# Cross-attention output projection regrouped into 128-token chunks, with a shared attention-output tile per four batches and residual rows reloaded from DRAM

A Trainium2 kernel in Tile, reviewed for correctness before it was run.

## The reference

~~~python
import numpy as np
import jax
import jax.numpy as jnp
def _softmax(x, axis=-1):
    return jax.nn.softmax(x, axis=axis)
def _gelu(x):
    return jax.nn.gelu(x, approximate=True)
def _silu(x):
    return jax.nn.silu(x)
def _sigmoid(x):
    return jax.nn.sigmoid(x)
def _layernorm(x, axis=-1, eps=1e-05):
    m = jnp.mean(x, axis=axis, keepdims=True)
    v = jnp.var(x, axis=axis, keepdims=True)
    return (x - m) / jnp.sqrt(v + eps)
def _scatter_add(tgt, idx, src, axis=0):
    return tgt.at[idx].add(src)
def _segment_sum(src, seg, n):
    return jax.ops.segment_sum(src, seg, n)
kernel_name = 'mk_pixart_seq_d1_seqx_r2_87c654'
def setup_inputs(seed: int=0):
    np.random.seed(seed)
    _w = jnp.asarray
    def _rec_inputs():
        import jax
        import jax.numpy as jnp
        _rk = jax.random.key(seed)
        x = -0.0002928 + 1 * jax.random.normal(jax.random.fold_in(_rk, 1), (16, 224, 512), jnp.float32)
        _lenS = 224 - jax.random.randint(jax.random.fold_in(_rk, 7), (16,), 0, max(1, 224 // 4) + 1, jnp.int32)
        _lenS2 = 750 - jax.random.randint(jax.random.fold_in(_rk, 8), (16,), 0, max(1, 750 // 4) + 1, jnp.int32)
        cond_1024 = 0.0061147 + 1.02565 * jax.random.normal(jax.random.fold_in(_rk, 11), (16, 512), jnp.float32)
        _ctx_1024P = jax.random.normal(jax.random.fold_in(_rk, 12), (16, 16, 512), jnp.float32)
        _ctx_1024c = jax.random.dirichlet(jax.random.fold_in(_rk, 512), 0.3 * jnp.ones((16,), jnp.float32), (16, 750))
        _ctx_1024t = jnp.einsum('bsk,bkd->bsd', _ctx_1024c, _ctx_1024P)
        _ctx_1024t = _ctx_1024t * jax.lax.rsqrt(jnp.mean(jnp.square(_ctx_1024t)) + 1e-12) * 0.953939
        ctx_1024 = -0.00265004 + 0.998804 * (_ctx_1024t + 0.3 * jax.random.normal(jax.random.fold_in(_rk, 612), (16, 750, 512), jnp.float32))
        return (x, cond_1024, ctx_1024)
    x, cond_1024, ctx_1024 = _rec_inputs()
    def _L0_xcond_setup():
        import jax, jax.numpy as jnp
        import numpy as np
        LN_EPS = 1e-06
        def _ln(x):
            mu = jnp.mean(x, axis=-1, keepdims=True)
            var = jnp.var(x, axis=-1, keepdims=True)
            return (x - mu) * jax.lax.rsqrt(var + LN_EPS)
        key = jax.random.key(seed)
        H, NH = (512, 16)
        B, N, S = (4, 512, 77)
        MLP = int(H * 4.0)
        ks = jax.random.split(key, 20)
        s = 1.0 / np.sqrt(H)
        return {'x': jax.random.normal(ks[0], (B, N, H), jnp.float32), 'c': jax.random.normal(ks[1], (B, H), jnp.float32), 'context': jax.random.normal(ks[2], (B, S, H), jnp.float32), 'W_mod': jax.random.normal(ks[3], (H, 6 * H), jnp.float32) * s, 'b_mod': jnp.zeros((6 * H,), jnp.float32), 'W_qkv': jax.random.normal(ks[4], (H, 3 * H), jnp.float32) * s, 'b_qkv': jnp.zeros((3 * H,), jnp.float32), 'W_proj': jax.random.normal(ks[5], (H, H), jnp.float32) * s, 'b_proj': jnp.zeros((H,), jnp.float32), 'W_qc': jax.random.normal(ks[6], (H, H), jnp.float32) * s, 'b_qc': jnp.zeros((H,), jnp.float32), 'W_kvc': jax.random.normal(ks[7], (H, 2 * H), jnp.float32) * s, 'b_kvc': jnp.zeros((2 * H,), jnp.float32), 'W_cproj': jax.random.normal(ks[8], (H, H), jnp.float32) * s, 'b_cproj': jnp.zeros((H,), jnp.float32), 'W_mlp1': jax.random.normal(ks[9], (H, MLP), jnp.float32) * s, 'b_mlp1': jnp.zeros((MLP,), jnp.float32), 'W_mlp2': jax.random.normal(ks[10], (MLP, H), jnp.float32) * (1.0 / np.sqrt(MLP)), 'b_mlp2': jnp.zeros((H,), jnp.float32)}
    _L0_xcond_all = _L0_xcond_setup()
    _L0_xcond_in = {k: v for k, v in _L0_xcond_all.items() if k in ('W_mod', 'b_mod', 'W_qkv', 'b_qkv', 'W_proj', 'b_proj', 'W_qc', 'b_qc', 'W_kvc', 'b_kvc', 'W_cproj', 'b_cproj', 'W_mlp1', 'b_mlp1', 'W_mlp2', 'b_mlp2')}
    del _L0_xcond_all
    return {'x': x, 'cond_1024': cond_1024, 'ctx_1024': ctx_1024, 'L0_xcond_W_mod': _L0_xcond_in['W_mod'], 'L0_xcond_b_mod': _L0_xcond_in['b_mod'], 'L0_xcond_W_qkv': _L0_xcond_in['W_qkv'], 'L0_xcond_b_qkv': _L0_xcond_in['b_qkv'], 'L0_xcond_W_proj': _L0_xcond_in['W_proj'], 'L0_xcond_b_proj': _L0_xcond_in['b_proj'], 'L0_xcond_W_qc': _L0_xcond_in['W_qc'], 'L0_xcond_b_qc': _L0_xcond_in['b_qc'], 'L0_xcond_W_kvc': _L0_xcond_in['W_kvc'], 'L0_xcond_b_kvc': _L0_xcond_in['b_kvc'], 'L0_xcond_W_cproj': _L0_xcond_in['W_cproj'], 'L0_xcond_b_cproj': _L0_xcond_in['b_cproj'], 'L0_xcond_W_mlp1': _L0_xcond_in['W_mlp1'], 'L0_xcond_b_mlp1': _L0_xcond_in['b_mlp1'], 'L0_xcond_W_mlp2': _L0_xcond_in['W_mlp2'], 'L0_xcond_b_mlp2': _L0_xcond_in['b_mlp2']}
def reference(x, cond_1024, ctx_1024, L0_xcond_W_mod, L0_xcond_b_mod, L0_xcond_W_qkv, L0_xcond_b_qkv, L0_xcond_W_proj, L0_xcond_b_proj, L0_xcond_W_qc, L0_xcond_b_qc, L0_xcond_W_kvc, L0_xcond_b_kvc, L0_xcond_W_cproj, L0_xcond_b_cproj, L0_xcond_W_mlp1, L0_xcond_b_mlp1, L0_xcond_W_mlp2, L0_xcond_b_mlp2):
    import jax
    import jax.numpy as jnp
    def _L0_xcond_ref(x, c, context, W_mod, b_mod, W_qkv, b_qkv, W_proj, b_proj, W_qc, b_qc, W_kvc, b_kvc, W_cproj, b_cproj, W_mlp1, b_mlp1, W_mlp2, b_mlp2):
        import jax, jax.numpy as jnp
        import numpy as np
        LN_EPS = 1e-06
        def _ln(x):
            mu = jnp.mean(x, axis=-1, keepdims=True)
            var = jnp.var(x, axis=-1, keepdims=True)
            return (x - mu) * jax.lax.rsqrt(var + LN_EPS)
        B, N, H = x.shape
        NH = 16
        hd = H // NH
        scale = hd ** (-0.5)
        c_proj = jax.nn.silu(c) @ W_mod + b_mod
        shift_a, scale_a, gate_a, shift_m, scale_m, gate_m = jnp.split(c_proj, 6, axis=-1)
        def modulate(t, shift, sc):
            return t * (1 + sc[:, None]) + shift[:, None]
        x_norm = modulate(_ln(x), shift_a, scale_a)
        qkv = x_norm @ W_qkv + b_qkv
        q, k, v = jnp.split(qkv, 3, axis=-1)
        q = q.reshape(B, N, NH, hd).transpose(0, 2, 1, 3)
        k = k.reshape(B, N, NH, hd).transpose(0, 2, 1, 3)
        v = v.reshape(B, N, NH, hd).transpose(0, 2, 1, 3)
        attn_w = jax.nn.softmax(jnp.einsum('bhqd,bhkd->bhqk', q, k) * scale, axis=-1)
        attn_out = jnp.einsum('bhqk,bhkd->bhqd', attn_w, v)
        attn_out = attn_out.transpose(0, 2, 1, 3).reshape(B, N, H)
        attn_out = attn_out @ W_proj + b_proj
        x = x + gate_a[:, None] * attn_out
        S = context.shape[1]
        q_c = _ln(x) @ W_qc + b_qc
        kv_c = _ln(context) @ W_kvc + b_kvc
        k_c, v_c = jnp.split(kv_c, 2, axis=-1)
        q_c = q_c.reshape(B, N, NH, hd).transpose(0, 2, 1, 3)
        k_c = k_c.reshape(B, S, NH, hd).transpose(0, 2, 1, 3)
        v_c = v_c.reshape(B, S, NH, hd).transpose(0, 2, 1, 3)
        c_attn_w = jax.nn.softmax(jnp.einsum('bhqd,bhsd->bhqs', q_c, k_c) * scale, axis=-1)
        c_attn_out = jnp.einsum('bhqs,bhsd->bhqd', c_attn_w, v_c)
        c_attn_out = c_attn_out.transpose(0, 2, 1, 3).reshape(B, N, H)
        c_attn_out = c_attn_out @ W_cproj + b_cproj
        x = x + c_attn_out
        x_norm2 = modulate(_ln(x), shift_m, scale_m)
        h = jax.nn.gelu(x_norm2 @ W_mlp1 + b_mlp1)
        h = h @ W_mlp2 + b_mlp2
        x = x + gate_m[:, None] * h
        return x
    x = _L0_xcond_ref(x, cond_1024, ctx_1024, L0_xcond_W_mod, L0_xcond_b_mod, L0_xcond_W_qkv, L0_xcond_b_qkv, L0_xcond_W_proj, L0_xcond_b_proj, L0_xcond_W_qc, L0_xcond_b_qc, L0_xcond_W_kvc, L0_xcond_b_kvc, L0_xcond_W_cproj, L0_xcond_b_cproj, L0_xcond_W_mlp1, L0_xcond_b_mlp1, L0_xcond_W_mlp2, L0_xcond_b_mlp2)
    return x
_drawn_inputs = setup_inputs
def setup_inputs(seed=0):
    import zlib
    import numpy as np
    out = dict(_drawn_inputs(seed))
    spreads = {'L0_xcond_b_mod': (0.0, 0.1),
     'L0_xcond_b_qkv': (0.0, 0.1),
     'L0_xcond_b_proj': (0.0, 0.1),
     'L0_xcond_b_qc': (0.0, 0.571),
     'L0_xcond_b_kvc': (0.0, 0.1),
     'L0_xcond_b_cproj': (0.0, 0.1),
     'L0_xcond_b_mlp1': (0.0, 0.1),
     'L0_xcond_b_mlp2': (0.0, 0.1)}
    factors = {}
    for name, (base, spread) in spreads.items():
        noise = np.random.default_rng([zlib.crc32(name.encode()), seed]).standard_normal(out[name].shape)
        drawn = base * np.exp(spread * noise) if base else spread * noise
        out[name] = jnp.asarray(drawn.astype(out[name].dtype))
    for name, factor in factors.items():
        out[name] = (out[name] * factor).astype(out[name].dtype)
    return out
~~~

## The kernel before

This version passed the check below.

Parts that the change does not touch are left out, as marked.

~~~python
from contextlib import ExitStack
import concourse.bass as bass
import concourse.tile as tile
from concourse import mybir
from concourse.masks import make_identity
from concourse._compat import with_exitstack
F32 = mybir.dt.float32
BF16 = mybir.dt.bfloat16
AF = mybir.ActivationFunctionType
ALU = mybir.AluOpType
AX = mybir.AxisListType
PSUM = bass.MemoryType.PSUM
EPS = 1e-6
class Ordered:
    class Engine:
        def __init__(self, tc, engine):
            self.tc, self.engine = tc, engine
        def __getattr__(self, name):
            f = getattr(self.engine, name)
            return lambda *args, **kw: self.tc.keep_in_program_order(f(*args, **kw))
    def __init__(self, tc):
        nc = tc.nc
# ... lines 23 to 49 left out
):
    nc = Ordered(tc)
    B, N, H = x.shape
    S = context.shape[1]
    MLP = w_mlp1.shape[1]
    P = 128
    NH = 16
    HD = H // NH
    KC = H // P
    NF = MLP // P
    HG = P // HD
    TP = 112
    TC = N // TP
    CP = 125
    CC = S // CP
    CH = CC // 2
    RG = 64
    PB = 2
    NP = B // PB
    PT = PB * TC
    HS = CH * CP
    PN = PB * N
    GB = 4
    GR = GB * N
    GT = 512
    NG = B * N // GT
    GC = GT // P
    HT = GT // 2
    NW = MLP // H
    NT = 3
    SCALE = float(HD) ** -0.5
    assert TC == 2 and N == TC * TP and S == CC * CP and PN <= 512 and TC * N <= 512
    const = ctx.enter_context(tc.tile_pool(name="const", bufs=1))
    small = ctx.enter_context(tc.tile_pool(name="small", bufs=4))
    dram = ctx.enter_context(tc.tile_pool(name="dram", bufs=1, space=bass.MemoryType.DRAM))
    ident = const.tile([P, P], F32, name="ident")
    make_identity(tc.nc, ident)
    eps = const.tile([P, 1], F32, name="eps")
    nc.gpsimd.memset(eps, EPS)
    neghalf = const.tile([P, 4], F32, name="neghalf")
    nc.gpsimd.memset(neghalf, -0.5)
    ones = const.tile([P, P], F32, name="ones")
    nc.gpsimd.memset(ones, 1.0)
    ident16 = const.tile([P, P], BF16, name="ident16")
    nc.vector.tensor_copy(ident16, ident)
    ones16 = const.tile([P, P], BF16, name="ones16")
    nc.gpsimd.memset(ones16, 1.0)
    nms = []
    for i in range(3):
        t = const.tile([TP, TC, HG, HD], BF16, name=f"nm{i}")
        nc.gpsimd.memset(t, 0.0)
        nms.append(t)
    def split_max(nm, m):
        r = small.tile(list(m.shape), F32, name="rest")
# ... lines 104 to 112 left out
    brow = const.tile([nbias, P], F32, name="brow")
    bcol = const.tile([P, nbias], F32, name="bcol")
    def bias_rows(pool, vec, rows, name):
        t = pool.tile([rows, vec.shape[0]], F32, name=name, bufs=1)
        nc.scalar.dma_start(out=t, in_=vec.partition_broadcast(rows))
        return t
    mod_t = const.tile([P, 4 * KC, B], F32, name="mod_t")
    i_shift_a, i_scale_a, i_shift_m, i_scale_m = 0, KC, 2 * KC, 3 * KC
    x_self = [dram.tile([TP, TC, H], F32, name=f"x_self{b}") for b in range(B)]
    x_cross = [dram.tile([GR, H], F32, name=f"x_cross{q}") for q in range(B // GB)]
    gate_d = [dram.tile([B, H], F32, name=f"gate_d{i}") for i in range(2)]
    def load_x(pool, src, bufs):
        t = pool.tile([TP, TC, H], F32, name="x", bufs=bufs)
# ... lines 126 to 129 left out
    def load_w(pool, w, name, bufs=1):
        kc = w.shape[0] // P
        t = pool.tile([P, kc, w.shape[1]], F32, name=name, bufs=bufs)
# ... lines 133 to 135 left out
    class Norm:
        def __init__(self, outs, ins, rows):
            self.outs, self.ins, self.rows = outs, ins, rows
            self.mv = small.tile([P, 4, 2], F32, name="mv", bufs=6)
        def stats(self, i):
            r = self.rows
            st = small.tile([P, 6], F32, name="stats")
            nc.vector.bn_stats(st[:r], self.ins[i])
            nc.vector.bn_aggr(self.mv[:r, i, :], st[:r])
        def apply(self):
            r, n = self.rows, len(self.ins)
            rstd = small.tile([P, 4], F32, name="rstd")
            nb = small.tile([P, 4], F32, name="nb")
# ... lines 149 to 161 left out
    def gate_rows(pool, which, lo, n, bufs):
        g = pool.tile([n, H], F32, name="gate", bufs=bufs)
# ... lines 164 to 170 left out
    def add_to_x(pool, ps, x_ap, bias, gate):
        r = ps.shape[0]
        t = pool.tile([r, H], F32, name="upd", bufs=2)
# ... lines 174 to 176 left out
        nc.gpsimd.tensor_tensor(x_ap, x_ap, t, ALU.add)
    def project_heads(ps, a_t, w, lo):
        for g in range(KC):
            mm(ps[:TP, :H], a_t[g][:, lo : lo + TP], w[:, g, :], start=(g == 0), stop=(g == KC - 1))
# ... lines 181 to 183 left out
    ws = self_pools.enter_context(tc.tile_pool(name="w_self", bufs=1))
    sa = self_pools.enter_context(tc.tile_pool(name="sa", bufs=3))
    mod_pool = ExitStack()
    mp = mod_pool.enter_context(tc.tile_pool(name="mod", bufs=2, side="right"))
    attention_psum = ExitStack()
    ps_s = attention_psum.enter_context(tc.tile_pool(name="at_s", bufs=1, space=PSUM))
    ps_mm = attention_psum.enter_context(tc.tile_pool(name="at_mm", bufs=3, space=PSUM))
    ps_o = attention_psum.enter_context(tc.tile_pool(name="at_o", bufs=1, space=PSUM))
# ... lines 192 to 195 left out
    c_in = mp.tile([B, H], F32, name="c_in", bufs=1)
# ... lines 197 to 202 left out
    c_act = mp.tile([B, H], F32, name="c_act", bufs=1)
# ... lines 204 to 207 left out
    bg = mp.tile([B, 2, H], F32, name="bg", bufs=1)
# ... lines 209 to 211 left out
    c_t = mp.tile([P, KC, B], F32, name="c_t", bufs=1)
    ps = ps_mm.tile([P, 512], F32, name="mm")
# ... lines 214 to 216 left out
    bqc = const.tile([P, KC], F32, name="bqc")
    def make_columns():
        ps = ps_mm.tile([P, 512], F32, name="mm")
        turn(ps[:, :nbias], brow, ident[:nbias, :nbias])
        nc.vector.tensor_copy(bcol, ps[:, :nbias])
        for i in (1, 4):
            sl = bcol[:, o_mod + i * KC : o_mod + (i + 1) * KC]
            nc.vector.tensor_scalar(sl, sl, 1.0, None, ALU.add)
        nc.vector.tensor_scalar(bqc, bcol[:, o_qc : o_qc + KC], SCALE, None, ALU.mult)
    def part_rows(i):
        ps = ps_mm.tile([P, 512], F32, name="mm")
        for k in range(KC):
            mm(ps[:B, :H], c_t[:, k, :], w_part[i][:, k, :], start=(k == 0), stop=(k == KC - 1))
        if i % 3 < 2:
            r = mp.tile([B, H], F32, name="part", bufs=2)
            nc.scalar.copy(r, ps[:B, :H])
            return r
        return ps
    def finish_part(i, ps):
        if i % 3 == 2:
            g = mp.tile([B, H], F32, name="gates", bufs=1)
            nc.vector.tensor_tensor(g, ps[:B, :H], bg[:, i // 3, :], ALU.add)
            nc.sync.dma_start(out=gate_d[i // 3], in_=g)
        else:
            slot = (i // 3) * 2 + i % 3
            rows, ps = ps, ps_mm.tile([P, 512], F32, name="mm")
            for m in range(KC):
                turn(ps[:, m * B : (m + 1) * B], rows[:, m * P : (m + 1) * P], ident[:B, :B])
            for m in range(KC):
                nc.vector.tensor_scalar(
                    mod_t[:, slot * KC + m, :], ps[:, m * B : (m + 1) * B],
                    bcol[:, o_mod + i * KC + m : o_mod + i * KC + m + 1], None, ALU.add,
                )
    def modulate(psum_ap, dst, b, k, i_shift, i_scale):
        nc.vector.tensor_scalar(
            dst, psum_ap, mod_t[:, i_scale + k, b : b + 1], mod_t[:, i_shift + k, b : b + 1],
            ALU.mult, ALU.add,
        )
    def transpose_pair(pool, psum, xn, p, i_shift, i_scale, k):
        ps = psum.tile([P, 512], F32, name="mm")
        for t in range(PT):
            turn(ps[:, t * TP : (t + 1) * TP], xn[t // TC][:, t % TC, k * P : (k + 1) * P], ident[:TP, :TP])
        xt = pool.tile([P, PN], F32, name="xt", bufs=2 * KC)
        for j in range(PB):
            modulate(ps[:, j * N : (j + 1) * N], xt[:, j * N : (j + 1) * N], PB * p + j, k, i_shift, i_scale)
        return xt
    def max_rows(pool, psum, nm):
        ps = psum.tile([P, 1024], BF16, name="mm")
        for c in range(TC):
            turn(ps[:, c * TP : (c + 1) * TP], nm[:, c].rearrange("p s d -> p (s d)"), ident16[:TP, :TP])
        row = pool.tile([P, N], BF16, name="mrow", bufs=2)
        nc.vector.tensor_copy(row, ps[:, :N])
        return row
    def weights_t(pool, psum, row, q_ap, k_ap, chunks, rows, bufs):
        st = psum.tile([P, HG, 512], F32, name="sc")
        n = len(chunks)
        for s in range(HG):
            mm(
                st[:rows, s, : n * N].rearrange("p (k t) -> p k t", k=n),
                ones16[s * HD : s * HD + NT, :rows],
                row[s * HD : s * HD + NT, :].unsqueeze(1).to_broadcast([NT, n, N]),
                start=True, stop=False,
            )
        for j, kc in enumerate(chunks):
            for s in range(HG):
                mm(
                    st[:rows, s, j * N : (j + 1) * N], k_ap(s, kc), q_ap(s),
                    start=False, stop=(j == n - 1),
                )
        pt = pool.tile([rows, HG, n * N], F32, name="pt", bufs=bufs)
        nc.scalar.activation(pt, st[:rows, :, : n * N], AF.Exp)
        return pt
    def values(o, pt, v_ap, chunks, rows, first):
        for j, kc in enumerate(chunks):
            for s in range(HG):
                mm(
                    o[s * HD : (s + 1) * HD, :N], v_ap(s, kc), pt[:, s, j * N : (j + 1) * N],
                    start=(first and j == 0), stop=False, skip_group_check=True,
                )
    def sums(o, pts, rows):
        for i, pt in enumerate(pts):
            for s in range(HG):
                mm(
                    o[s * HD : (s + 1) * HD, N : 2 * N], ones[:rows, :HD], pt[:, s, :],
                    start=False, stop=(i == len(pts) - 1), skip_group_check=True,
                )
    def normalize(pool, o, dst):
        nc.vector.reciprocal(dst, o[:, N : 2 * N])
        nc.vector.tensor_tensor(dst, o[:, :N], dst, ALU.mult)
    def value_bias(pool, psum, w, vec, o_v, name):
        t = bias_rows(pool, vec, TP, name)
        ps = psum.tile([P, 512], F32, name="mm")
        for g in range(KC):
            rep = small.tile([P, TP], F32, name="rep", bufs=2)
            nc.vector.tensor_copy(rep, bcol[:, o_v + g : o_v + g + 1].to_broadcast([P, TP]))
            mm(ps[:TP, :H], rep, w[:, g, :], start=(g == 0), stop=(g == KC - 1))
        nc.vector.tensor_tensor(t, ps[:TP, :H], t, ALU.add)
        return t
    def run(plan, key):
        for f in plan.pop(key, ()):
            f()
    def halves(products):
        parts = []
        def first():
            parts.append(products())
            next(parts[0])
        return first, lambda: next(parts[0], None)
    def whole(products):
        for _ in products:
            pass
# ... lines 327 to 329 left out
    def load_ctx(b, hf):
        for c in range(hf * CH, (hf + 1) * CH):
            t = cw["cx"].tile([CP, H], F32, name="cx")
            nc.sync.dma_start(out=t, in_=context[b, c * CP : (c + 1) * CP, :])
            cx[b, c] = t
        ts = [cx[b, c] for c in range(hf * CH, (hf + 1) * CH)]
# ... lines 336 to 339 left out
    def load_cross():
        mod_pool.close()
        cw["pool"] = p = cross_weights.enter_context(tc.tile_pool(name="w_cross", bufs=1, side="right"))
        cw["qc"] = load_w(p, w_qc, "wqc")
        cw["proj"] = load_w(p, w_cproj, "wcproj")
        cw["mx"] = cross_weights.enter_context(tc.tile_pool(name="mx", bufs=4, side="right"))
        p = context_pools.enter_context(tc.tile_pool(name="w_kv", bufs=1, side="right"))
        cw["k"], cw["v"] = (load_w(p, w_kvc[:, i * H : (i + 1) * H], f"wkvc{i}") for i in range(2))
        cw["cx"] = context_pools.enter_context(tc.tile_pool(name="cx", bufs=2 * CH, side="right"))
    if True:
        qk = {}
        vs = {}
        at = {}
        xts = {}
        xns = {}
        norms = {}
        gate = {}
        def project_qk(p, m):
            ps = ps_mm.tile([P, 512], F32, name="mm")
# ... lines 359 to 365 left out
            t = sa.tile([P, PN], F32, name="qk", bufs=6)
            bm = bcol[:, o_qkv + m : o_qkv + m + 1]
            if m < KC:
                nc.vector.tensor_scalar(t, ps[:, :PN], bm, SCALE, ALU.add, ALU.mult)
            else:
                nc.scalar.activation(t, ps[:, :PN], AF.Identity, bias=bm)
            qk[p, m] = t
        def project_v(p, c):
            ps = ps_mm.tile([P, 512], F32, name="mm")
# ... lines 375 to 379 left out
            t = sa.tile([TP, H], F32, name="v", bufs=2 * PT)
            nc.scalar.copy(t, ps[:TP, :H])
            vs[p, c] = t
        def fetch(p):
            for b in range(PB * p, PB * (p + 1)):
                xs[b] = load_x(sa, tokens(x, b), 6)
        def norm_begin(p):
            for b in range(PB * p, PB * (p + 1)):
                xns[b] = sa.tile([TP, TC, H], F32, name="xn", bufs=PB)
                norms[b] = Norm(
                    [xns[b][:, c, :] for c in range(TC)], [xs[b][:, c, :] for c in range(TC)], TP
                )
        def turn_x(p, k):
            xts.setdefault(p, []).append(
                transpose_pair(
                    sa, ps_mm, [xns[PB * p + j] for j in range(PB)], p, i_shift_a, i_scale_a, k
                )
            )
        def project(p, t):
            b, c = PB * p + t // TC, t % TC
            if c == 0:
                gate[b] = gate_rows(sa, 0, b * N, TP, 2)
            ps = ps_mm.tile([P, 512], F32, name="mm")
            yield from project_heads(ps, at[p], wproj, t * TP)
# ... lines 404 to 410 left out
        for p in range(NP):
# ... lines 412 to 441 left out
            if n < NP:
# ... lines 443 to 453 left out
                for t in range(PT):
                    at_slot(p, 5 + t // 2, t % 2, lambda n=n, t=t: project_v(n, t))
                at_slot(p, 7, 0, lambda n=n: whole(project_qk(n, 0)))
                at_slot(p, 7, 1, lambda n=n: whole(project_qk(n, KC)))
        def self_scores(p, g, j, nm):
            sc = ps_s.tile([P, HG, 512], F32, name="sc")
# ... lines 460 to 467 left out
            m = small.tile([TP, TC, HG], F32, name="m")
# ... lines 469 to 474 left out
        def self_weights(p, g, j, row):
            return weights_t(
                sa, ps_s, row,
                lambda s: qk[p, g][s * HD : (s + 1) * HD, j * N : (j + 1) * N],
                lambda s, kc: qk[p, KC + g][
# ... lines 480 to 483 left out
        def add_keys(pt):
            acc = sa.tile([TP, HG, N], F32, name="acc", bufs=1)
            nc.vector.tensor_tensor(acc, pt[:, :, :N], pt[:, :, N:], ALU.add)
            return acc
        def self_values(p, g, j, pt, acc):
            o = ps_o.tile([P, 512], F32, name="o")
# ... lines 490 to 493 left out
            sums(o, [acc], TP)
            if g == 0 and j == 0:
                at[p] = []
            if j == 0:
                at[p].append(sa.tile([P, PN], F32, name="at", bufs=2 * KC))
            return lambda: normalize(sa, o, at[p][g][:, j * N : (j + 1) * N])
        norm_begin(0)
        for j in range(PB):
            norms[j].all()
        rows = [part_rows(i) for i in range(2)]
        make_columns()
        for i in range(2):
            finish_part(i, rows[i])
        load_part(2)
        load_part(3)
        fetch(1)
        wproj = load_w(ws, w_proj, "wproj")
        for k in range(KC):
            turn_x(0, k)
        whole(project_qk(0, 0))
        whole(project_qk(0, KC))
        for t in range(PT):
            project_v(0, t)
        bproj = value_bias(sa, ps_mm, wproj, b_proj, o_qkv + 2 * KC, "bproj")
        units = [(p, g, j) for p in range(NP) for g in range(KC) for j in range(PB)]
        was = None
        finish = None
        for i, (p, g, j) in enumerate(units):
            u = g * PB + j
            nm = nms[i % 3]
            self_scores(p, g, j, nm)
            if finish:
                finish()
            run(plan, (p, u, 0))
            if was:
                pt = self_weights(*was, row)
            row = max_rows(sa, ps_mm, nm)
            if was:
                acc = add_keys(pt)
# ... lines 533 to 537 left out
            if left == 16:
                for hf in range(2):
                    load_ctx(0, hf)
                for c in range(TC):
                    first[c] = cw["mx"].tile([P, H], F32, name="mx")
                    nc.sync.dma_start(out=first[c][:TP], in_=x_self[0][:, c, :])
            if left in (10, 8):
                cnorms[0, left == 8].all()
# ... lines 546 to 550 left out
        for t in range(PT):
            whole(project(NP - 1, t))
        assert not plan
    self_pools.close()
# ... lines 555 to 557 left out
    def mlp_begin():
        context_pools.close()
        p = mlp_in.enter_context(tc.tile_pool(name="ml_in", bufs=1, side="right", reuse_waits="tile"))
# ... lines 561 to 563 left out
        mlp["h"][0] = p.tile([P, KC, GT], F32, name="h0")
    def mlp_weights(pool, name):
        i = len(mlp["w1"])
        mlp["w1"].append(load_w(pool, w_mlp1[:, i * H : (i + 1) * H], name))
    def combine(engine, a11, a12, a21, a22, s1, s2, s3, s4):
        engine.tensor_tensor(s1, a21, a22, ALU.add)
        engine.tensor_tensor(s3, a11, a21, ALU.subtract)
        engine.tensor_tensor(s2, s1, a11, ALU.subtract)
# ... lines 572 to 577 left out
    def mlp_sums(engine, pool, i):
        w = mlp["w1"][i]
        mlp["ws"][i] = ws = pool.tile([P, 3, 2, HT], F32, name=f"ws{i}", bufs=1)
# ... lines 581 to 585 left out
    def mlp_load(i):
        q, lo = divmod(i * P, GR)
        mx[i] = cw["mx"].tile([P, H], F32, name="mx")
        nc.sync.dma_start(out=mx[i], in_=x_cross[q][lo : lo + P, :])
    def mlp_norm(i):
        Norm([mx[i]], [mx[i]], P).all()
    def mlp_turn(psum, i):
        q, c = divmod(i, GC)
        if c == 0:
            mlp["xt"] = mlp["in"].tile([P, KC, GT], F32, name="mxt")
        xn = mx.pop(i)
        ps = psum.tile([P, 512], F32, name="mm")
        for k in range(KC):
            turn(ps[:, k * P : (k + 1) * P], xn[:, k * P : (k + 1) * P], ident)
        lo, hi = i * P, (i + 1) * P
        while lo < hi:
            b = lo // N
            to = min((b + 1) * N, hi)
            for k in range(KC):
                at = k * P - i * P
                modulate(
                    ps[:, at + lo : at + to], mlp["xt"][:, k, lo - q * GT : to - q * GT], b, k,
# ... lines 608 to 610 left out
    def mlp_turned(engine):
        mlp["tt"] = tt = mlp["in"].tile([P, 3, 2, HT], F32, name="tt")
# ... lines 613 to 623 left out
    class First:
# ... lines 625 to 634 left out
        def product(self, bank, p, begin):
            left, right = self.blocks[p]
            for r in range(2):
                for k in range(2):
                    mm(
                        bank[:, r * HT : (r + 1) * HT], left[:, k, r * P : (r + 1) * P], right[:, k, :],
                        start=(begin and r == 0 and k == 0), stop=(k == 1), skip_group_check=True,
                    )
        def part(self):
            return cw["mx"].tile([P, H], F32, name="mx")
# ... lines 645 to 651 left out
        def begin(self, a, c):
# ... lines 653 to 656 left out
            self.product(c, 2, True)
            nc.vector.tensor_tensor(self.p1, c, self.p1, ALU.add)
        def rest(self, b):
            a = self.a
# ... lines 661 to 667 left out
            self.product(a, 7, False)
            nc.vector.tensor_tensor(p5, a, p5, ALU.add)
            self.out(p5, 1, 1)
            self.product(b, 3, False)
            nc.vector.tensor_tensor(u2, b, u2, ALU.add)
            self.out(u2, 0, 1)
            self.product(a, 4, False)
            self.out(a, 1, 0)
    wqc, wcproj, wkc, wvc = cw["qc"], cw["proj"], cw["k"], cw["v"]
    cxt_pool = context_pools.enter_context(tc.tile_pool(name="cxt", bufs=3, side="right", reuse_waits="tile"))
    with tc.tile_pool(name="ca", bufs=2, reuse_waits="tile") as ca:
        xs = {}
        xns = {}
        cxt = {}
# ... lines 682 to 684 left out
        vt = {}
        at = {}
        norms = {}
        def turn_ctx(b, c):
            if c % CH == 0:
                cxt[b, c // CH] = cxt_pool.tile([P, KC, HS], F32, name="cxt")
            ps = ps_mm.tile([P, 512], F32, name="mm")
# ... lines 692 to 697 left out
        def project_k(b, m, hf):
            if hf == 0:
                kt[b, m] = ca.tile([P, S], F32, name="kt", bufs=2)
            ps = ps_mm.tile([P, 512], F32, name="mm")
# ... lines 702 to 706 left out
            nc.scalar.activation(
                kt[b, m][:, hf * HS : (hf + 1) * HS], ps[:, :HS], AF.Identity,
                bias=bcol[:, o_kvc + m : o_kvc + m + 1],
            )
        def project_v(b, c):
            vt[b, c] = ca.tile([CP, H], F32, name="vt", bufs=2 * CC)
            ps = ps_mm.tile([P, 512], F32, name="mm")
            lo = (c % CH) * CP
            for k in range(KC):
                mm(
                    ps[:CP, :H], cxt[b, c // CH][:, k, lo : lo + CP], wvc[:, k, :],
                    start=(k == 0), stop=(k == KC - 1),
                )
            nc.scalar.copy(vt[b, c], ps[:CP, :H])
        def fetch(b):
            xs[b] = load_x(ca, x_self[b], 3)
        def norm_begin(b):
            xns[b] = ca.tile([TP, TC, H], F32, name="xn", bufs=1)
            norms[b] = Norm(
                [xns[b][:, c, :] for c in range(TC)], [xs[b][:, c, :] for c in range(TC)], TP
            )
        def turn_x(b, k):
            if k == 0:
                xt[b] = ca.tile([P, KC, N], F32, name="xt", bufs=1)
            ps = ps_mm.tile([P, 512], F32, name="mm")
# ... lines 732 to 737 left out
        def project_q(b, m):
            ps = ps_mm.tile([P, 512], F32, name="mm")
            for k in range(KC):
                mm(
                    ps[:, :N], wqc[:, k, m * P : (m + 1) * P], xt[b][:, k, :],
                    start=(k == 0), stop=(k == KC - 1),
                )
            t = ca.tile([P, N], F32, name="qt", bufs=2)
            nc.scalar.activation(t, ps[:, :N], AF.Identity, bias=bqc[:, m : m + 1], scale=SCALE)
            qt[b, m] = t
        def project(b, c, ps=None):
            if ps is None:
                ps = ps_mm.tile([P, 512], F32, name="mm")
            whole(project_heads(ps, at[b], wcproj, c * TP))
            add_to_x(ca, ps[:TP, :H], xs[b][:, c, :], bcproj[0], None)
            if c == TC - 1:
                lo = b % GB * N
                nc.sync.dma_start(
                    out=x_cross[b // GB][lo : lo + N, :].rearrange("(c p) d -> p c d", p=TP), in_=xs[b]
                )
        bcproj = []
        def make_bcproj():
            bcproj.append(value_bias(ca, ps_mm, wcproj, b_cproj, o_kvc + KC, "bcproj"))
        plan = {}
        def at_slot(b, g, slot, f):
            plan.setdefault((b, g, slot), []).append(f)
        for b in range(B):
            n = b + 1
            for g in range(KC):
                f, m = (b, g + 1) if g < KC - 1 else (n, 0)
                if f < B:
                    for hf in range(2):
                        at_slot(b, g, hf, lambda f=f, m=m, hf=hf: project_k(f, m, hf))
                    at_slot(b, g, (5, 3, 5, 5)[g], lambda f=f, m=m: project_q(f, m))
            if b:
                at_slot(b, 1, 4, lambda b=b: project(b - 1, 0))
                at_slot(b, 3, 4, lambda b=b: project(b - 1, 1))
            else:
                for c in range(4):
                    at_slot(0, c // 2, 3 + c % 2, lambda c=c: project_v(0, c))
                at_slot(0, 2, 0, make_bcproj)
            at_slot(b, 0, 2, lambda b=b: project_v(b, 4))
            at_slot(b, 0, 4, lambda b=b: project_v(b, 5))
            if n < B:
                for c in range(CH):
                    at_slot(b, 0, 3 if b else 5, lambda n=n, c=c: turn_ctx(n, c))
                    at_slot(b, 2, 3, lambda n=n, c=c: turn_ctx(n, CH + c))
                for c, (u, slot) in enumerate(((1, 2), (2, 2), (2, 4), (3, 3))):
                    at_slot(b, u, slot, lambda n=n, c=c: project_v(n, c))
                for k in range(0, KC, 2):
# ... lines 788 to 793 left out
            if n == B:
# ... lines 795 to 797 left out
                at_slot(b, 2, 2, mlp_begin)
                at_slot(b, 3, 1, lambda: mlp_weights(cw["pool"], "wqc"))
                for c, (u, slot) in enumerate(((2, 4), (2, 5), (3, 1), (3, 2))):
                    at_slot(b, u, slot, lambda c=c: mlp_turn(ps_mm, c))
            if b + 2 < B:
                for hf in range(2):
# ... lines 804 to 813 left out
        class Unit:
# ... lines 815 to 817 left out
            def scores(self, n):
                b, g = self.b, self.g
                st = ps_s.tile([P, HG, 512], F32, name="sc")
                for j in range(2):
                    kc = 2 * n + j
                    for s in range(HG):
# ... lines 824 to 827 left out
                        )
                return st
            def keep(self, n, st):
                if n == 0:
                    self.top = ca.tile([CP, HG, N], F32, name="top", bufs=2)
                for j in range(2):
                    half = st[:CP, :, j * N : (j + 1) * N]
                    if n == 0 and j == 0:
                        nc.vector.tensor_copy(self.top, half)
                    else:
                        nc.vector.tensor_tensor(self.top, self.top, half, ALU.max)
                pt = ca.tile([CP, HG, 2 * N], F32, name="pt", bufs=2 * CH)
                nc.scalar.copy(pt, st[:CP, :, : 2 * N])
                self.pts.append(pt)
            def maxima(self):
                parts = []
                banks = [ps_mm.tile([P, 512], F32, name="mm") for _ in range(2)]
                for s in range(HG):
                    for c in range(TC):
                        for i, (r, n) in enumerate(((0, RG), (RG, CP - RG))):
                            lo = (s * TC + c) * n
                            turn(
# ... lines 850 to 852 left out
                for i, n in enumerate((RG, CP - RG)):
                    m = small.tile([TP, HG, TC], F32, name=f"mc{i}")
# ... lines 855 to 857 left out
                    )
                    parts.append(m)
                self.m = small.tile([TP, HG, TC], F32, name="mc")
                nc.vector.tensor_tensor(self.m, *parts, ALU.min)
            def subtract(self, h):
                bc = ps_o.tile([P, 512], F32, name="o")
                for s in range(2):
                    for c in range(TC):
                        lo = s * N + c * TP
                        col = self.m[:, 2 * h + s, c : c + 1].to_broadcast([TP, CP])
                        turn(bc[:CP, lo : lo + TP], col, ident[:TP, :TP])
                less = bc[:CP, : 2 * N].rearrange("p (s t) -> p s t", s=2).unsqueeze(2)
                for pt in self.pts:
                    w4 = pt[:, 2 * h : 2 * h + 2, :].rearrange("p s (k t) -> p s k t", k=2)
                    nc.vector.tensor_tensor(w4, w4, less.to_broadcast([CP, 2, 2, N]), ALU.add)
            def weights(self, h):
                if h == 0:
                    self.acc = ca.tile([CP, HG, N], F32, name="acc", bufs=2)
                acc = self.acc[:, 2 * h : 2 * h + 2, :]
                for n, pt in enumerate(self.pts):
                    w = pt[:, 2 * h : 2 * h + 2, :]
                    nc.scalar.activation(w, w, AF.Exp)
                    if n == 0:
                        nc.gpsimd.tensor_tensor(acc, w[:, :, :N], w[:, :, N:], ALU.add)
                    else:
                        for j in range(2):
                            nc.gpsimd.tensor_tensor(acc, acc, w[:, :, j * N : (j + 1) * N], ALU.add)
            def values(self):
                b, g = self.b, self.g
                self.o = ps_o.tile([P, 512], F32, name="o")
                for n in range(CH):
                    values(
                        self.o, self.pts[n], lambda s, kc: vt[b, kc][:, (g * HG + s) * HD : (g * HG + s + 1) * HD],
                        (2 * n, 2 * n + 1), CP, n == 0,
                    )
                sums(self.o, [self.acc], CP)
            def finish(self):
                t = ca.tile([P, N], F32, name="at", bufs=2 * KC)
                normalize(ca, self.o, t)
                at.setdefault(self.b, []).append(t)
        fetch(0)
        for hf in range(2):
            for c in range(hf * CH, (hf + 1) * CH):
                turn_ctx(0, c)
            load_ctx(1, hf)
            project_k(0, 0, hf)
        for k in range(0, KC, 2):
            turn_x(0, k)
        project_q(0, 0)
        units = [(b, g) for b in range(B) for g in range(KC)]
        cur = prev = last = None
        for b, g in units:
            cur, prev, last = Unit(b, g), cur, prev
            if last:
                last.values()
            for n in range(CH):
                st = cur.scores(n)
                if n == 0 and last:
                    last.finish()
                cur.keep(n, st)
                run(plan, (b, g, 2 * n))
                if n < 2 and prev:
                    prev.subtract(n)
                if n == 0 and prev:
                    prev.weights(0)
                run(plan, (b, g, 2 * n + 1))
                if n == 1 and prev:
                    prev.weights(1)
            cur.maxima()
        sc = ps_s.tile([P, HG, 512], F32, name="sc")
# ... lines 928 to 937 left out
        mlp_turned(nc.vector)
        mlp_sums(nc.vector, mlp["in"], 1)
        for m in range(KC):
            gelu(sc[:, m], mlp["h"][0][:, m], m)
        cur.values()
        cur.finish()
        ahead = First(1)
        ahead.begin(*(ps_mm.tile([P, 512], F32, name="mm") for _ in range(2)))
        tail = ps_s.tile([P, HG, 512], F32, name="sc")
        for c in range(TC):
            project(B - 1, c, tail[:, c])
        assert not plan
    with tc.tile_pool(name="ml", bufs=3, reuse_waits="tile") as ml:
        for i in range(1, NW):
            mlp["h"][i] = ml.tile([P, KC, GT], F32, name=f"h{i}", bufs=1)
        mlp_weights(ml, "w1_3")
        ahead.rest(tail[:, 2])
        mlp_sums(nc.vector, ml, 2)
        attention_psum.close()
        mlp["w2"] = [load_w(ml, w_mlp2[i * H : (i + 1) * H, :], f"w2_{i}") for i in range(NW)]
        bmlp2 = bias_rows(ml, b_mlp2, P, "bmlp2")
        resid = {}
        def sums_2():
            for i in range(NW // 2):
                t12 = (
                    cw["pool"].tile([P, KC, H], F32, name="wcproj") if i == 0
                    else ml.tile([P, KC, H], F32, name="w2t12", bufs=1)
                )
                t4 = ml.tile([P, KC, HT], F32, name=f"w2t4_{i}", bufs=1)
# ... lines 967 to 970 left out
                )
                mlp["wt"].append((t12[:, :, :HT], t12[:, :, HT:], t4))
        def fetch(i):
            t = ml.tile([P, H], F32, name="xr")
            q, lo = divmod(i * P, GR)
            nc.sync.dma_start(out=t, in_=x_cross[q][lo : lo + P, :])
            resid[i] = t, gate_rows(ml, 1, i * P, P, 3)
        with (
            tc.tile_pool(name="ml_p", bufs=2, space=PSUM, reuse_waits="tile") as ps_p,
            tc.tile_pool(name="ml_mm", bufs=2, space=PSUM, reuse_waits="tile") as ps_mm,
        ):
            def bank(name):
                return ps_p.tile([P, 512], F32, name=name)
# ... lines 984 to 987 left out
            def second(q, half, between):
# ... lines 989 to 998 left out
                upd = [ml.tile([P, H], F32, name="upd") for _ in range(2)]
                lo, hi = slice(0, HT), slice(HT, H)
                def product(ps, left, right, begin):
                    for i in range(n):
                        for k in range(KC):
                            mm(
                                ps[:, :HT], left[i][:, k, :], right[i][:, k, :],
                                start=(begin and i == 0 and k == 0), stop=(i == n - 1 and k == KC - 1),
                                skip_group_check=True,
                            )
                def evict(j, cols, ps):
                    nc.vector.tensor_tensor(upd[j][:, cols], ps[:, :HT], bmlp2[:, cols], ALU.add)
                def add(j, cols, ps):
                    nc.vector.tensor_tensor(upd[j][:, cols], ps[:, :HT], upd[j][:, cols], ALU.add)
                def close(j):
                    x_r, gate = resid.pop(c0 + j)
                    nc.gpsimd.tensor_tensor(upd[j], upd[j], gate, ALU.mult)
                    nc.gpsimd.tensor_tensor(x_r, x_r, upd[j], ALU.add)
                    lo = (c0 + j) * P
                    nc.sync.dma_start(out=out.flatten_outer_dims()[lo : lo + P, :], in_=x_r)
                s1 = [ml.tile([P, KC, P], F32, name="s1", bufs=2) for _ in range(n)]
                for j in range(2):
# ... lines 1021 to 1023 left out
                for i in range(n):
                    nc.vector.tensor_tensor(s1[i], a21[i], a22[i], ALU.add)
                    nc.vector.tensor_tensor(a21[i], a11[i], a21[i], ALU.subtract)
                evict(0, lo, a)
# ... lines 1028 to 1030 left out
                product(c, a12, b21, True)
                add(0, lo, c)
                for i in range(n):
                    nc.vector.tensor_tensor(a12[i], a12[i], a11[i], ALU.subtract)
# ... lines 1035 to 1079 left out
_INS = [
# ... lines 1081 to 1086 left out
_OUTS = [((16, 224, 512), "float32")]
def kernel(**inputs):
# ... lines 1089 to 1095 left out
    for name in _INS:
        a = _np.ascontiguousarray(inputs[name])
        arrays[f"in_{name}_dram"] = a
        args.append(nc.dram_tensor(f"in_{name}_dram", a.shape, _mybir.dt.from_np(a.dtype), kind="ExternalInput").ap())
    for i, (shape, dtype) in enumerate(_OUTS):
        dt = _mybir.dt.from_np(_np.dtype(dtype))
        args.append(nc.dram_tensor(f"out_{i}_dram", shape, dt, kind="ExternalOutput").ap())
# ... lines 1103 to 1108 left out
~~~

## The change

The cross-attention projection used to work on 112-token halves of a batch. The new version gathers the normalized attention output of four batches (896 tokens) into one tile `at[q]` of shape `[P, KC, GR]` and projects it in seven full 128-token chunks, so that 28 projections replace 32. The residual rows of each chunk are reloaded from `x_self` by `project_load`, updated, and stored contiguously to `x_cross`. The normalization input `x` then needs only two buffers, and `value_bias` takes its row count as a parameter.

~~~diff
--- before.py
+++ after.py
@@ -302,16 +302,16 @@
                 )
     def normalize(pool, o, dst):
         nc.vector.reciprocal(dst, o[:, N : 2 * N])
         nc.vector.tensor_tensor(dst, o[:, :N], dst, ALU.mult)
-    def value_bias(pool, psum, w, vec, o_v, name):
-        t = bias_rows(pool, vec, TP, name)
+    def value_bias(pool, psum, w, vec, o_v, name, rows):
+        t = bias_rows(pool, vec, rows, name)
         ps = psum.tile([P, 512], F32, name="mm")
         for g in range(KC):
-            rep = small.tile([P, TP], F32, name="rep", bufs=2)
-            nc.vector.tensor_copy(rep, bcol[:, o_v + g : o_v + g + 1].to_broadcast([P, TP]))
-            mm(ps[:TP, :H], rep, w[:, g, :], start=(g == 0), stop=(g == KC - 1))
-        nc.vector.tensor_tensor(t, ps[:TP, :H], t, ALU.add)
+            rep = small.tile([P, P], F32, name="rep", bufs=2)
+            nc.vector.tensor_copy(rep, bcol[:, o_v + g : o_v + g + 1].to_broadcast([P, P]))
+            mm(ps[:rows, :H], rep[:, :rows], w[:, g, :], start=(g == 0), stop=(g == KC - 1))
+        nc.vector.tensor_tensor(t, ps[:rows, :H], t, ALU.add)
         return t
     def run(plan, key):
         for f in plan.pop(key, ()):
             f()
@@ -513,9 +513,9 @@
         whole(project_qk(0, 0))
         whole(project_qk(0, KC))
         for t in range(PT):
             project_v(0, t)
-        bproj = value_bias(sa, ps_mm, wproj, b_proj, o_qkv + 2 * KC, "bproj")
+        bproj = value_bias(sa, ps_mm, wproj, b_proj, o_qkv + 2 * KC, "bproj", TP)
         units = [(p, g, j) for p in range(NP) for g in range(KC) for j in range(PB)]
         was = None
         finish = None
         for i, (p, g, j) in enumerate(units):
@@ -718,9 +718,9 @@
                     start=(k == 0), stop=(k == KC - 1),
                 )
             nc.scalar.copy(vt[b, c], ps[:CP, :H])
         def fetch(b):
-            xs[b] = load_x(ca, x_self[b], 3)
+            xs[b] = load_x(ca, x_self[b], 2)
         def norm_begin(b):
             xns[b] = ca.tile([TP, TC, H], F32, name="xn", bufs=1)
             norms[b] = Norm(
                 [xns[b][:, c, :] for c in range(TC)], [xs[b][:, c, :] for c in range(TC)], TP
@@ -744,21 +744,33 @@
                 )
             t = ca.tile([P, N], F32, name="qt", bufs=2)
             nc.scalar.activation(t, ps[:, :N], AF.Identity, bias=bqc[:, m : m + 1], scale=SCALE)
             qt[b, m] = t
-        def project(b, c, ps=None):
+        def project_load(i):
+            t = ca.tile([P, H], F32, name="xr", bufs=2)
+            at = i * P
+            while at < (i + 1) * P:
+                b, r = divmod(at, N)
+                c, r = divmod(r, TP)
+                n = min(TP - r, (i + 1) * P - at)
+                nc.sync.dma_start(out=t[at - i * P : at - i * P + n, :], in_=x_self[b][r : r + n, c, :])
+                at += n
+            xr[i] = t
+        def project(i, ps=None):
             if ps is None:
                 ps = ps_mm.tile([P, 512], F32, name="mm")
-            whole(project_heads(ps, at[b], wcproj, c * TP))
-            add_to_x(ca, ps[:TP, :H], xs[b][:, c, :], bcproj[0], None)
-            if c == TC - 1:
-                lo = b % GB * N
-                nc.sync.dma_start(
-                    out=x_cross[b // GB][lo : lo + N, :].rearrange("(c p) d -> p c d", p=TP), in_=xs[b]
-                )
+            q, lo = divmod(i * P, GR)
+            for g in range(KC):
+                mm(ps[:, :H], at[q][:, g, lo : lo + P], wcproj[:, g, :], start=(g == 0), stop=(g == KC - 1))
+            x_r = xr.pop(i)
+            add_to_x(ca, ps[:, :H], x_r, bcproj[0], None)
+            nc.sync.dma_start(out=x_cross[q][lo : lo + P, :], in_=x_r)
+        def chunks(b):
+            return range(b * N // P, (b + 1) * N // P)
+        xr = {}
         bcproj = []
         def make_bcproj():
-            bcproj.append(value_bias(ca, ps_mm, wcproj, b_cproj, o_kvc + KC, "bcproj"))
+            bcproj.append(value_bias(ca, ps_mm, wcproj, b_cproj, o_kvc + KC, "bcproj", P))
         plan = {}
         def at_slot(b, g, slot, f):
             plan.setdefault((b, g, slot), []).append(f)
         for b in range(B):
@@ -769,10 +781,11 @@
                     for hf in range(2):
                         at_slot(b, g, hf, lambda f=f, m=m, hf=hf: project_k(f, m, hf))
                     at_slot(b, g, (5, 3, 5, 5)[g], lambda f=f, m=m: project_q(f, m))
             if b:
-                at_slot(b, 1, 4, lambda b=b: project(b - 1, 0))
-                at_slot(b, 3, 4, lambda b=b: project(b - 1, 1))
+                for i, u in zip(chunks(b - 1), (1, 3)):
+                    at_slot(b, u - 1, 0, lambda i=i: project_load(i))
+                    at_slot(b, u, 4, lambda i=i: project(i))
             else:
                 for c in range(4):
                     at_slot(0, c // 2, 3 + c % 2, lambda c=c: project_v(0, c))
                 at_slot(0, 2, 0, make_bcproj)
@@ -891,11 +904,12 @@
                         (2 * n, 2 * n + 1), CP, n == 0,
                     )
                 sums(self.o, [self.acc], CP)
             def finish(self):
-                t = ca.tile([P, N], F32, name="at", bufs=2 * KC)
-                normalize(ca, self.o, t)
-                at.setdefault(self.b, []).append(t)
+                q, r = divmod(self.b, GB)
+                if r == 0 and self.g == 0:
+                    at[q] = ca.tile([P, KC, GR], F32, name="at", bufs=1)
+                normalize(ca, self.o, at[q][:, self.g, r * N : (r + 1) * N])
         fetch(0)
         for hf in range(2):
             for c in range(hf * CH, (hf + 1) * CH):
                 turn_ctx(0, c)
@@ -943,10 +957,11 @@
         cur.finish()
         ahead = First(1)
         ahead.begin(*(ps_mm.tile([P, 512], F32, name="mm") for _ in range(2)))
         tail = ps_s.tile([P, HG, 512], F32, name="sc")
-        for c in range(TC):
-            project(B - 1, c, tail[:, c])
+        for j, i in enumerate(chunks(B - 1)):
+            project_load(i)
+            project(i, tail[:, j])
         assert not plan
     with tc.tile_pool(name="ml", bufs=3, reuse_waits="tile") as ml:
         for i in range(1, NW):
             mlp["h"][i] = ml.tile([P, KC, GT], F32, name=f"h{i}", bufs=1)
~~~

## The check

The check is the build for the chip, then a run in the instruction-level simulator with its race detector on. The run must end, and the outputs must be finite and agree with the reference within bounds. The ways it can end:

A. it passes
B. a data race: two accesses to the same memory (SBUF, PSUM or DRAM) that nothing orders, a PSUM bank conflict among them
C. a semaphore race: a wait that different increments can meet, or an increment or clear that is not ordered with a wait and can change what the wait sees
D. deadlock or hang: instructions wait on each other for ever, whether the build finds the cycle, the simulator stops, or the run times out
E. NaN or inf turns up in an output or on the way
F. wrong values: finite, but they differ from the reference by more than the check allows
G. a read of memory that was never written or still holds another tile's data, or an access out of bounds
H. the build refuses the kernel: no space, an operand or instruction that the hardware rules do not allow, or a check of the builder such as low-precision accumulation
I. the chip stops the program with an error

## The review, before the run

**Chunk arithmetic.** `chunks(b)` is `range(b*N//P, (b+1)*N//P)`. It gives [0], [1,2], [3,4], [5,6], then [7], [8,9] and so on, 28 chunks in all. Each chunk ends at or before token `(b+1)*N`, so its data is complete once batch b is finished. Since 896 = 7·128, no chunk crosses a group, and `zip(chunks(b - 1), (1, 3))` drops none. Safe.

**Residual reload.** `project_load` splits at batch edges and at the 112-row halves. It reads `x_self[b][r : r + n, c, :]`, which matches the former `"(c p) d -> p c d"` layout. The pieces cover all 128 rows of `t`. The local `at` shadows the dict only inside that function. Safe.

**Bias and PSUM.** `rep` is 128 wide and sliced with `rep[:, :rows]`; both callers pass `rows`. `mm(ps[:, :H], ...)` fills one bank. In the tail, chunks 26 and 27 use `tail[:, 0]` and `tail[:, 1]`, and `ahead.rest` uses `tail[:, 2]`. Safe.

**`x` with two buffers.** `xs[b]` no longer waits for the projection; only the normalization visible here reads it. `xr` has two buffers, and each load in the plan is consumed one unit later. Safe.

**Space.** `at` grows from 8·896 = 7168 to 14336 bytes per partition. `xr` adds 4096 and the dropped `x` buffer returns 4096. A rough sum of the visible pools in this phase is 209 KB. The Trainium skill's "SBUF — State Buffer" page gives about 208 KiB usable. That is tight but probably fits.

**Lifetime of `at[q]`, the least trusted place.** The tile is made in `finish`: `at[q] = ca.tile([P, KC, GR], F32, name="at", bufs=1)`. There is one slot, so the first write of `at[1]` must wait for every reader of `at[0]`.

- **Writer of `at[1]`.** `cur, prev, last = Unit(b, g), cur, prev` makes `last` two units old. Unit (4,0) is therefore finished during unit (4,2), at n == 0, before `cur.keep(0, st)`. Its `normalize` starts with `nc.vector.reciprocal(dst, ...)`, the first write of `at[1]`.
- **Last reader of `at[0]`.** `chunks(3)` is [5, 6]. Chunk 5 is projected at (4, 1, 4), before that write. Chunk 6 is projected at (4, 3, 4), a whole unit after it. Its matmul reads `at[0][:, g, 768:896]`.

So the reciprocal in unit (4,2) needs a slot that is released only by a matmul in unit (4,3). Going through `Ordered`, every engine call is handed to `keep_in_program_order`, so neither side can move around its own engine's earlier work. The cycle closes as follows:

1. VectorE waits at the reciprocal for `at[0]` to be released.
2. `keep(0, st)` of unit (4,2) comes later on VectorE, so the `sc` tile in `ps_s` (`bufs=1`) keeps its reader pending.
3. The scores of (4,2) at n = 1 need that only `sc` slot, so TensorE stops.
4. The projection of chunk 6 comes later on TensorE and never issues, so `at[0]` is never released.

The `o` slot in `ps_o` (`bufs=1`) is held by the same blocked normalize, which also stops `subtract(0)`.

The old code did not have this. `at` had `bufs=2 * KC`, eight per-head-group tiles, so batch b's outputs took the slots of batch b−2, whose projections were already issued. The new lifetime needs two group tiles, or chunk 6 projected before the finish of (4,0). Groups 0, 1 and 2 all meet the same overlap. In the first four batches only one group exists, so nothing shows there.

This should surface as a slot deadlock when the build schedules the kernel. It would escape only if `Ordered`, whose body is partly hidden, leaves TensorE or VectorE free to reorder.

**Numerics.** The same fp32 products and sums are regrouped by rows, so no new error arises.

Chances: A 5%, B 1%, C 1%, D 84%, E 1%, F 1%, G 2%, H 5%, I 0%.

Forecast: D

## The result

The version deadlocked.

~~~text
DeadlockException: Deadlock detected!
Tile cx_9013 (needed by I-9014, InstDMACopy from kernel.py::20) is waiting for a slot of tag 'cx' (without tag= or offset=, a tile's tag is its name) of pool 'cx' (bufs=6); all of that tag's slots are held by cx_8233, cx_8235, cx_8237, cx_8632, cx_8634, cx_8636.
Tile at_8917 (needed by I-8918, InstReciprocal from kernel.py::20) is waiting for a slot of tag 'at' (without tag= or offset=, a tile's tag is its name) of pool 'ca' (bufs=1); all of that tag's slots are held by at_5808.
Tile o_8943 (needed by I-8944, InstMatmult from kernel.py::20) is waiting for a slot of tag 'o' (without tag= or offset=, a tile's tag is its name) of pool 'at_o' (bufs=1); all of that tag's slots are held by o_8879.
If the tiles on a line above must be live at the same time, raise bufs= for their tag or give some of them another tag.
  line 1118, in kernel: with _tile.TileContext(nc) as tc:
~~~

## The repair

A later version passed the same check. Against the failing version:

~~~diff
--- before.py
+++ after.py
@@ -677,19 +677,18 @@
     cxt_pool = context_pools.enter_context(tc.tile_pool(name="cxt", bufs=3, side="right", reuse_waits="tile"))
     with tc.tile_pool(name="ca", bufs=2, reuse_waits="tile") as ca:
         xs = {}
         xns = {}
         cxt = {}
         xt = {}
         qt = {}
         kt = {}
         vt = {}
-        at = {}
         norms = {}
         def turn_ctx(b, c):
             if c % CH == 0:
                 cxt[b, c // CH] = cxt_pool.tile([P, KC, HS], F32, name="cxt")
             ps = ps_mm.tile([P, 512], F32, name="mm")
             for k in range(KC):
                 turn(ps[:, k * CP : (k + 1) * CP], cx[b, c][:, k * P : (k + 1) * P], ident[:CP, :CP])
             lo = (c % CH) * CP
             nc.scalar.copy(
@@ -754,43 +753,47 @@
                 n = min(TP - r, (i + 1) * P - at)
                 nc.sync.dma_start(out=t[at - i * P : at - i * P + n, :], in_=x_self[b][r : r + n, c, :])
                 at += n
             xr[i] = t
         def project(i, ps=None):
             if ps is None:
                 ps = ps_mm.tile([P, 512], F32, name="mm")
             q, lo = divmod(i * P, GR)
             for g in range(KC):
-                mm(ps[:, :H], at[q][:, g, lo : lo + P], wcproj[:, g, :], start=(g == 0), stop=(g == KC - 1))
+                mm(ps[:, :H], at[:, g, lo : lo + P], wcproj[:, g, :], start=(g == 0), stop=(g == KC - 1))
             x_r = xr.pop(i)
             add_to_x(ca, ps[:, :H], x_r, bcproj[0], None)
             nc.sync.dma_start(out=x_cross[q][lo : lo + P, :], in_=x_r)
         def chunks(b):
             return range(b * N // P, (b + 1) * N // P)
         xr = {}
+        at = ca.tile([P, KC, GR], F32, name="at", bufs=1)
         bcproj = []
         def make_bcproj():
             bcproj.append(value_bias(ca, ps_mm, wcproj, b_cproj, o_kvc + KC, "bcproj", P))
         plan = {}
         def at_slot(b, g, slot, f):
             plan.setdefault((b, g, slot), []).append(f)
         for b in range(B):
             n = b + 1
             for g in range(KC):
                 f, m = (b, g + 1) if g < KC - 1 else (n, 0)
                 if f < B:
                     for hf in range(2):
                         at_slot(b, g, hf, lambda f=f, m=m, hf=hf: project_k(f, m, hf))
                     at_slot(b, g, (5, 3, 5, 5)[g], lambda f=f, m=m: project_q(f, m))
             if b:
                 for i, u in zip(chunks(b - 1), (1, 3)):
                     at_slot(b, u - 1, 0, lambda i=i: project_load(i))
                     at_slot(b, u, 4, lambda i=i: project(i))
+                if n == B:
+                    for i in chunks(b):
+                        at_slot(b, 3, 5, lambda i=i: project_load(i))
             else:
                 for c in range(4):
                     at_slot(0, c // 2, 3 + c % 2, lambda c=c: project_v(0, c))
                 at_slot(0, 2, 0, make_bcproj)
             at_slot(b, 0, 2, lambda b=b: project_v(b, 4))
             at_slot(b, 0, 4, lambda b=b: project_v(b, 5))
             if n < B:
                 for c in range(CH):
                     at_slot(b, 0, 3 if b else 5, lambda n=n, c=c: turn_ctx(n, c))
@@ -899,22 +902,20 @@
                 b, g = self.b, self.g
                 self.o = ps_o.tile([P, 512], F32, name="o")
                 for n in range(CH):
                     values(
                         self.o, self.pts[n], lambda s, kc: vt[b, kc][:, (g * HG + s) * HD : (g * HG + s + 1) * HD],
                         (2 * n, 2 * n + 1), CP, n == 0,
                     )
                 sums(self.o, [self.acc], CP)
             def finish(self):
-                q, r = divmod(self.b, GB)
-                if r == 0 and self.g == 0:
-                    at[q] = ca.tile([P, KC, GR], F32, name="at", bufs=1)
-                normalize(ca, self.o, at[q][:, self.g, r * N : (r + 1) * N])
+                r = self.b % GB
+                normalize(ca, self.o, at[:, self.g, r * N : (r + 1) * N])
         fetch(0)
         for hf in range(2):
             for c in range(hf * CH, (hf + 1) * CH):
                 turn_ctx(0, c)
             load_ctx(1, hf)
             project_k(0, 0, hf)
         for k in range(0, KC, 2):
             turn_x(0, k)
         project_q(0, 0)
@@ -953,19 +954,18 @@
         mlp_sums(nc.vector, mlp["in"], 1)
         for m in range(KC):
             gelu(sc[:, m], mlp["h"][0][:, m], m)
         cur.values()
         cur.finish()
         ahead = First(1)
         ahead.begin(*(ps_mm.tile([P, 512], F32, name="mm") for _ in range(2)))
         tail = ps_s.tile([P, HG, 512], F32, name="sc")
         for j, i in enumerate(chunks(B - 1)):
-            project_load(i)
             project(i, tail[:, j])
         assert not plan
     with tc.tile_pool(name="ml", bufs=3, reuse_waits="tile") as ml:
         for i in range(1, NW):
             mlp["h"][i] = ml.tile([P, KC, GT], F32, name=f"h{i}", bufs=1)
         mlp_weights(ml, "w1_3")
         ahead.rest(tail[:, 2])
         mlp_sums(nc.vector, ml, 2)
         attention_psum.close()
~~~

## Which parts matter

Each of these was run through the same check:

- only the part of the repair at lines 686 to 686 (from `at = {}`) of the failing version: deadlocked, as before
- only the part of the repair at lines 788 to 788 (from `else:`) of the failing version: deadlocked, as before
- the repair without its part at lines 686 to 686 (from `at = {}`) of the failing version: passed the check
- the repair without its part at lines 763 to 763 (from `mm(ps[:, :H], at[q][:, g, lo : lo + P], wcproj[:, g, :], start=(g == 0`) of the failing version: was refused by the build ("IndexError: too many indices for AP: access pattern is 2-dimensional, but 3 were indexed /   line 933, in kernel_body: run(plan, (b, g, 2 * n)) /   line 317, in run: f()")
- the repair without its part at lines 962 to 962 (from `project_load(i)`) of the failing version: passed the check

## Why

The fault is the lifetime of one tile. `finish` makes `at[q] = ca.tile([P, KC, GR], F32, name="at", bufs=1)` when `r == 0 and self.g == 0`, so the first write of `at[1]` needs the slot that `at[0]` holds. That slot is freed only after every reader of `at[0]`.

In code order:

1. In the trip of unit (4,2), `last` is unit (4,0). `last.values()` fills its `self.o`, `cur.scores(0)` follows, and `last.finish()` creates `at[1]`. Its first write is `nc.vector.reciprocal(dst, ...)`.
2. Still at n == 0, `prev.subtract(0)` takes another tile from `ps_o` (one slot) and transposes into it on TensorE.
3. One trip later, in (4,3,4), `project(6)` reads `at[0][:, g, 768:896]`. It is the last reader of `at[0]`.

So the waiter comes before the holder's last reader. The reciprocal waits for `project(6)`. Those matmuls stand behind the transposes of `subtract(0)` on TensorE, where `Ordered` keeps program order. The transposes wait for the `o` slot, whose reader is the stopped `normalize`. The circle is closed.

The numbers fit if tiles and instructions share one counter. From `o_8879`, `values` and `sums` issue 24 + 4 matmuls, up to 8907. The scores tile is 8908 and its 8 matmuls end at 8916, with one matmul assumed per inner step. The next number is `at_8917`, written by I-8918, the InstReciprocal. `o_8879` is therefore the accumulator that this same `finish` must read. `o_8943`, wanted by an InstMatmult, is then the next visible `ps_o` tile, `bc` of `subtract(0)`. The `cx` line looks like a consequence: `turn_ctx` reads those tiles on the stopped TensorE. The calls that load them are partly left out, so this is not counted.

**The repair.** One tile, `at = ca.tile([P, KC, GR], F32, name="at", bufs=1)`, now serves the whole phase, `finish` writes `at[:, self.g, r * N : (r + 1) * N]`, and `project` reads `at[:, g, lo : lo + P]`. No slot changes hands, so only overlapping bytes need order. Batch 4 writes columns 0–223 of the tile. Their last earlier readers are chunks 0 and 1, projected during batches 1 and 2. Chunk 6 reads columns 768–895, which are next written in batch 7. The other two column ranges work out likewise: chunk 3 is projected in batch 3 before batch 5 writes, and chunk 5 in batch 4 before batch 6 writes. This is a cure, at no extra space, and the passing run had the race detector on.

**What the runs of parts decide.**

- Deleting `at = {}` is not needed: the repair passed without it, and alone it still deadlocked.
- Removing `project_load(i)` from the tail is not needed: the repair passed with the line kept.
- The added early load for the last batch, at `else:`, does not cure: alone it still deadlocked.
- Leaving `at[q]` in `project` gave an IndexError, because `at` is now a tile and not a dict. This shows that the line must change together with the tile; it says nothing separate about the deadlock.

By the argument above, the new `at` tile and the lines in `finish` and `project` that use it are the cure. The three were not run alone, and no run tells whether they need the early load beside them.

**Not settled.** The repair without both load edits was not run. Raising `bufs` to 2, as the message suggests, was not run; it costs another 14336 bytes per partition. Projecting chunk 6 before the finish of (4,0) was not run either.

## On a chip

No program reaches the chip, because the build itself raises `DeadlockException`. If the same waits were issued by hand, the engines would wait for ever: the Trainium skill's "Debugging Trainium Hangs" page names an unsatisfiable set of waits as a cause of kernel hangs.

## The review in hindsight

The review named the cause and the letter. The deciding step was setting the first write of `at[1]`, at n == 0 of unit (4,2), against the last read of `at[0]`, at (4, 3, 4), with `bufs=1`.

One link is a true wait but not the place where TensorE first stops. Step 3 says "The scores of (4,2) at n = 1 need that only `sc` slot, so TensorE stops." TensorE stops earlier. The unit loop calls `prev.subtract(n)` at n == 0, before the scores of n = 1, and the tool lists a matmul waiting for `o` and no tile of tag `sc`. The review had this route too, in "which also stops `subtract(0)`", but as an aside. Reading the loop body in order would have made it the main link. The forecast does not depend on it.

Its two suggested cures, two group tiles or an earlier projection of chunk 6, are not the one taken. The repair kept a single tile and let disjoint columns be reused. The review's own column range, 768:896, set against the columns 0–223 that batch 4 writes, points to that third way.

## What to carry to other kernels

When small rotating tiles are merged into one larger tile per group, find the first write of the next group's tile and the last read of the current one in program order, and compare them with `bufs`. Software pipelines that finish a unit two trips late and project it later still can make the groups overlap. One tile kept for the whole phase has no slot handover and takes no more space than one group tile. Before using it, check for every column range that each write of the new group comes, in program order, after the last read of the old data it replaces, since a write placed earlier would give wrong values.
